# A change to a kernel

A Trainium2 kernel in raw Bass. Each change is traced through the code before it is run; then its result is given, and at the end why.

## The inputs

From the reference program:

~~~python
kernel_name = 'mk_gnn_resnorm_d4_gnn_r32_a93b61'
~~~

The reference program's inputs, by name, type and shape:

~~~text
x: float32 [3125, 256]
src: int32 [50000]
dst: int32 [50000]
edge_attr_50: float32 [50000, 50]
edge_type_2: int32 [50000]
edge_weight: float32 [50000]
L1_gnn_query: float32 [64, 256]
L1_gnn_gate_w1: float32 [512, 256]
L1_gnn_gate_b1: float32 [256]
L1_gnn_gate_w2: float32 [256, 256]
L1_gnn_gate_b2: float32 [256]
L1_gnn_W1: float32 [2, 768, 512]
L1_gnn_q1: float32 [512, 4]
L1_gnn_k1: float32 [512, 4]
L1_gnn_b1: float32 [512]
L1_gnn_W2: float32 [2, 512, 512]
L1_gnn_q2: float32 [512, 4]
L1_gnn_k2: float32 [512, 4]
L1_gnn_b2: float32 [512]
L1_gnn_W3: float32 [2, 512, 128]
L1_gnn_q3: float32 [128, 1]
L1_gnn_k3: float32 [128, 1]
L1_gnn_b3: float32 [128]
L1_gnn_proj_w: float32 [128, 256]
L1_gnn_proj_b: float32 [256]
L2_gnn_aw_W: float32 [256, 256]
L2_gnn_aw_b: float32 [256]
L2_gnn_m1_W: float32 [50, 256]
L2_gnn_m1_b: float32 [256]
L2_gnn_m2_W: float32 [256, 256]
L2_gnn_m2_b: float32 [256]
L2_gnn_o1_W: float32 [256, 256]
L2_gnn_o1_b: float32 [256]
L2_gnn_o2_W: float32 [256, 256]
L2_gnn_o2_b: float32 [256]
L3_gnn_W: float32 [256, 256]
L3_gnn_b: float32 [256]
~~~

## The kernel

This version passes the check below. Parts that the changes do not touch are left out, as marked.

~~~python
from contextlib import ExitStack
import numpy as np
import concourse.bass as bass
from concourse import mybir
F32 = mybir.dt.float32
I32 = mybir.dt.int32
ALU = mybir.AluOpType
ACT = mybir.ActivationFunctionType
AX = mybir.AxisListType
N, E, D = 3125, 50000, 256
P = 125
NT, ET = N // P, E // P
EC = 100
NEC = ET // EC
# ... lines 15 to 18 left out
G = 4
NG = NCH // G
STAGES = NG + 2
NCOL = (STAGES + 2) * G
LV = 6
U = 16
HF = 4
Q4 = U // HF
STEPS = ET + NT - 1
KS = -(-STEPS // U) * U
NODE_SHIFT = 0.5 / P - 0.5
T = 12
# ... lines 31 to 36 stand in the diff
BIG = 1.0e30
def host_constants():
    t = np.arange(R) % K
    masks = np.zeros((128, LV + 1, G, 128), np.float32)
    for lv in range(LV):
        b = t // (1 << lv)
        masks[:, lv] = ((b[:, None] + 1 == b[None, :]) & (b[None, :] % 2 == 1))[:, None, :]
    ident = np.eye(128, dtype=np.float32)
    masks[:, LV] = ident[:, None, :]
# ... lines 46 to 52 left out
    return dict(c_masks=masks, c_heads=heads, c_ident=ident, c_iota=np.ascontiguousarray(iota), c_column=column, c_tri=tri,
                c_low=np.ascontiguousarray(tri.T))
# ... lines 55 to 64 left out
    def sb(self, name, shape, dt=F32):
        return self.ctx.enter_context(self.nc.sbuf_tensor(f"{self.phase}_{name}_sb", shape, dt))
    def ps(self, name, shape=(128, 512)):
        return self.ctx.enter_context(self.nc.psum_tensor(f"{self.phase}_{name}_ps", list(shape), F32))
    def sem(self, name):
        self.sems.append(self.nc.alloc_semaphore(f"{self.phase}_{name}"))
        return self.sems[-1]
EP, EF = 125, 400
SUBS = 4
WIN = 8
NF = 4
BATCH, NBATCH = 25, 5
SPLIT = 13
def layer0_list(nc, mem, dr, col, turns):
# ... lines 79 to 87 left out
    offset, total, first = mem.sb("offset", [EP, 1]), mem.sb("total", [EP, 1]), mem.sb("first", [EP, 1])
# ... lines 89 to 93 left out
    NTB = BATCH * SUBS
# ... lines 95 to 105 left out
     packed, added, rho_made, rho_turned, rho_copied, stored) = (mem.sem(n) for n in (
         "landed", "angles", "sines", "ranked", "counted", "wins", "win_made", "plane_made", "turned", "copied",
         "dve_picked", "packed", "added", "rho_made", "rho_turned", "rho_copied", "stored"))
    vec = nc.vector
    half_rows = (SPLIT, BATCH - SPLIT)
    def pick_tiles(b):
        at = b * NTB
# ... lines 113 to 320 left out
    masks = mem.sb("masks", [128, LV + 1, G, 128])
# ... lines 322 to 344 left out
    vec = nc.vector
# ... lines 346 to 357 left out
            def load(group, q):
                rows = dr["rho"].rearrange("c r -> (c r)")[bass.ds(group * (G * R), G * R)]
                sp.dma_start(rb[q][:].rearrange("p g r -> p (g r)"), rows.partition_broadcast(128)).then_inc(
                    (sems["rb_in0"], sems["rb_in1"])[q], 16)
# ... lines 362 to 571 left out
    shape = [EC, NEC, P]
# ... lines 573 to 576 left out
    k["etile"] = mem.sb("k_etile", [1, KS + U], I32)
# ... lines 578 to 584 left out
    k["first"] = mem.sb("k_first", [EC, NEC], I32)
# ... lines 586 to 589 left out
    shape = [EC, NEC, P]
# ... lines 591 to 598 left out
    f = {n: mem.sb("f_" + n, shape) for n in ints}
# ... lines 600 to 617 left out
    landed, floats, counted, placed = (mem.sem("o_" + n) for n in ("landed", "floats", "counted", "placed"))
    stored, back, turned, copied = (mem.sem("o_" + n) for n in ("stored", "back", "turned", "copied"))
    member, summed, taken, cosine = (mem.sem("o_" + n) for n in ("member", "summed", "taken", "cosine"))
    local, ends_made, dl_turned, dl_copied, masked, mask_out = (mem.sem("o_" + n) for n in (
        "local", "ends_made", "dl_turned", "dl_copied", "masked", "mask_out"))
    vec = nc.vector
# ... lines 624 to 663 left out
            vec.memset(keep["etile"][:], 0)
# ... lines 665 to 669 left out
            vec.tensor_copy(keep["first"][:], f["dst"][:, :, 0])
# ... lines 671 to 763 left out
                    vec.tensor_copy(keep["etile"][0:1, 0:KS], ps[0:1, :]).then_inc(taken, 1)
# ... lines 765 to 873 left out
    return dict(pr=projection_buffers(mem, 6, 512, 4), gw1=mem.sb("gw1", [128, 4, D]), gw2=mem.sb("gw2", [128, 2, D]),
                gb1=mem.sb("gb1", [128, 2]), gb2=mem.sb("gb2", [128, 2]), gc=mem.sb("gc", [128, 2]),
                qc=mem.sb("qc", [128, 2]), qb=mem.sb("qb", [128, 2, P]), xb=mem.sb("xb", [P, 2, 512]),
                kb=mem.sb("kb", [P, 2, 8]))
def source_order(nc, mem, dr, keep, gate):
    src, tile, lane = mem.sb("src", [P, ET]), mem.sb("tile", [P, ET]), mem.sb("lane", [P, ET])
    hot, running = mem.sb("hot", [P, NT, ET]), mem.sb("running", [P, NT, ET])
    before, count, base = mem.sb("before", [P, NT]), mem.sb("count", [P, NT]), mem.sb("base", [P, NT])
    place, step = mem.sb("place", [P, ET]), mem.sb("step", [P, ET])
# ... lines 883 to 887 left out
    landed, blanked, cleared, counted, totals, spread, started, passed, listed = (mem.sem(n) for n in (
        "landed", "blanked", "cleared", "counted", "totals", "spread", "begun", "passed", "listed"))
# ... lines 890 to 892 left out
    vec, mm, pr = nc.vector, nc.tensor.matmul, gate["pr"]
# ... lines 894 to 1020 left out
def group_edges(nc, pool, dr, keep, tiles, sem):
    for t in tiles:
        nc.gpsimd.indirect_dma_start(
            out=dr["grouped"], out_offset=bass.IndirectOffsetOnAxis(ap=keep["place"][:, t:t + 1], axis=0),
            in_=keep["value"][:, t, :], in_offset=None).then_inc(sem, 16)
def put_queries(nc, qe, keep, t, qsb, sem):
    nc.gpsimd.indirect_dma_start(
        out=qe, out_offset=bass.IndirectOffsetOnAxis(ap=keep["q_row"][:, t:t + 1], axis=0),
        in_=qsb[:, t].rearrange("p r h -> p (r h)"), in_offset=None).then_inc(sem, 16)
def node_tiles(nc, keep, first, count):
    _, tiles = nc.values_load_multi_w_load_instructions(keep["nk"][0:1, bass.ds(first, count)], engines=(mybir.EngineType.DVE,),
                                                        min_val=0, max_val=NT - 1)
    return tiles
def part_tiles(nc, keep, s, engine):
    parts = T // HF
# ... lines 1036 to 1048 stand in the diff
    first = mem.sb("first", [EC, NEC, 2, H])
    flat = agg[0:EC].rearrange("p t f -> p (t f)")
# ... lines 1051 to 1054 left out
    mk = mem.sb("mk", [HT, 3, MW])
    sel = mem.sb("sel", [P, 1, T // HF, HF, P])
# ... lines 1057 to 1059 left out
    hot = mem.sb("hot", [H4, 8 + T])
# ... lines 1061 to 1074 left out
    (landed, held, first_in, edge_in, spread, q_summed, q_taken, blank, cleared) = (nm(n) for n in (
        "landed", "held", "first_in", "edge_in", "spread", "q_summed", "q_taken", "blank", "cleared"))
    cut_made, cut_out = nm("cut_made"), [nm(f"cut_out{p}") for p in range(T // HF)]
    x_in, m_in = [nm(f"x{q}") for q in range(3)], [nm(f"m{q}") for q in range(3)]
    (scored, score_turned, ends_made, ends_listed, carried, carry_turned, ready, exped, grown_made, weights_turned,
     weights_made, mask_used, parted, acted, summed, added) = (nm(n) for n in (
         "scored", "score_turned", "ends_made", "ends_listed", "carried", "carry_turned", "ready", "exped", "grown_made",
# ... lines 1082 to 1087 stand in the diff
            for c in range(NEC):
                nc.gpsimd.indirect_dma_start(
                    out=first[:, c].rearrange("p r h -> p (r h)"), out_offset=None, in_=q_table,
                    in_offset=bass.IndirectOffsetOnAxis(ap=keep["first"][:, c:c + 1], axis=0)).then_inc(first_in, 16)
            for step in range(STEPS):
                q, j = step // T % 3, step % T
                if step >= 3 * T and step % HF == 0:
                    pool.wait_ge(summed, step - 2 * T + HF)
                nc.gpsimd.indirect_dma_start(
                    out=gx[:, q, j, :], out_offset=None, in_=table, in_offset=bass.IndirectOffsetOnAxis(
                        ap=keep["row_step"][:, step:step + 1], axis=0)).then_inc(x_in[q], 16)
        @block.sync
        def _(sp):
# ... lines 1101 to 1105 left out
            sp.dma_start(hot[:], dr["c_heads"]).then_inc(landed, 16)
            for q in range(3):
                sp.dma_start(mk[:, q, :], dr["masks"][q, 0:HT, :]).then_inc(m_in[q], 16)
# ... lines 1109 to 1131 stand in the diff
        def _(act):
            def weights(s):
                act.wait_ge(ready, s + 1)
                nc.scalar.activation(wexp[:], dw[:], ACT.Exp).then_inc(exped, 1)
            def scale(s, q):
                act.wait_ge(weights_made, s + 1)
                for j in range(T):
                    for h in range(H - 1 if j < shared * HF else H):
# ... lines 1140 to 1145 stand in the diff
                nc.scalar.copy(qs[:, :, h], psw[h % 2][0:P, 0:KS]).then_inc(q_taken, 1)
# ... lines 1147 to 1160 stand in the diff
                pe.wait_ge(scored, s + 1)
                pe.nop().then_inc(held, 1)
                nc.tensor.transpose(pst[0:HT, 0:P], al[:].rearrange("p h t -> p (h t)"), ident[0:P, 0:P]).then_inc(
                    score_turned, 1)
            def list_ends(s):
                pe.wait_ge(ends_made, s + 1)
                pe.nop().then_inc(held, 1)
                for n in range(2):
                    last = mm(psc[0:H, n * T:n * T + T], lhs[:, n, :], hot[0:HT, 8:8 + T], start=True, stop=True)
# ... lines 1170 to 1215 left out
            list_ends(0)
# ... lines 1217 to 1223 stand in the diff
                    with pe.If(tiles[p] < NT):
                        sums(s, q, p, True)
                    with pe.If(tiles[p] > NT - 1):
                        sums(s, q, p, False)
                    if ahead:
                        if p == 0:
                            list_ends(s + 1)
                        elif p == 1:
# ... lines 1232 to 1244 stand in the diff
            vec.memset(ones[:], 1.0)
# ... lines 1246 to 1253 stand in the diff
            for c in range(NEC):
                vec.tensor_copy(qedge[c][:, 0], first[:, c])
# ... lines 1256 to 1347 left out
            def grow_and_add(n, tile, steps):
                dve.wait_ge(summed, n + steps + T)
                here = agg[:, bass.ds(tile, 1), 0:F].rearrange("p o f -> p (o f)")
                for h in range(H):
                    at, inside = h * (W + 1), h % (H // banks) * (W + 1)
# ... lines 1353 to 1356 left out
            def add_part(s, p, firsts):
# ... lines 1358 to 1363 left out
                with dve.If(firsts[p] > NT - 1):
                    tiles = node_tiles(nc, keep, n, HF)
                    for j in range(HF):
                        if p or j:
# ... lines 1368 to 1374 stand in the diff
                hot_nodes(s, 1)
                firsts = last_head(s, q, 1, loads=True)
# ... lines 1377 to 1387 stand in the diff
                    grow(s + 1)
                    hot_nodes(s + 1, 0)
                add_part(s, 2, firsts)
                if ahead:
                    take_weights(s + 1, nxt)
                    last_head(s + 1, nxt, 0)
            score(0, 0, 1)
            spread_in_tiles(0, 0, 1)
            spread_over_tiles(0)
            shift(0, 0)
            score(1, 1, 1)
            grow(0)
            hot_nodes(0, 0)
# ... lines 1401 to 1411 stand in the diff
    return dict(stats=mem.sb("stats", [P, 6]), mv=mem.sb("mv", [P, 2]), var=mem.sb("var", [P, 1]),
# ... lines 1413 to 1415 left out
    vec = nc.vector
# ... lines 1417 to 1426 left out
    vec = nc.vector
# ... lines 1428 to 1433 left out
    return dict(blocks=blocks, width=width, heads=heads, outs=outs,
                w=mem.sb("w", [128, blocks, 2, width]), wt=mem.sb("wt", [128, outs, 2, blocks * 128]),
                qk=mem.sb("qk", [128, outs, 2, heads]), wk=mem.sb("wk", [128, blocks, 2, 2 * heads]),
                psx=[mem.ps(f"x{r}") for r in range(2)], psk=mem.ps("k"))
# ... lines 1438 to 1458 left out
def table_row(pr, xsb, r):
    H, W = pr["heads"], pr["width"] // pr["heads"]
# ... lines 1461 to 1464 left out
def nodes_gate(nc, mem, dr, keep, mt, gate):
    LAST, GN, RING = len(GROUPS) - 1, 4, 3
# ... lines 1467 to 1485 left out
    vec, mm = nc.vector, nc.tensor.matmul
    HALVES = [(g, GROUPS[g][a:a + 2]) for g in range(LAST + 1) for a in range(0, len(GROUPS[g]), 2)]
# ... lines 1488 to 1563 left out
            def turn(k):
                g, some = HALVES[k]
                pe.wait_ge(xt_in[g % 2], 16 * (g // 2 + 1))
                if k:
                    pe.wait_ge(y_taken, k)
                for j, t in enumerate(some):
                    at = (t - GROUPS[g].start) * P
                    for b in range(2):
                        last = mm(psy[0:P, j, :], xt[:, g % 2, b, at:at + P], mt[:, b, :], start=(b == 0), stop=(b == 1))
                last.then_inc(y_made, 1)
# ... lines 1574 to 1647 left out
            def hidden(g):
                n = len(GROUPS[g]) * P
                act.wait_ge(gh_made, g + 1)
                for o in range(2):
                    last = nc.scalar.activation(ght[:, o, 0:n], psg[:, o, 0:n], ACT.Relu, bias=gc[:, o:o + 1])
                last.then_inc(ght_made, 1)
# ... lines 1654 to 1690 left out
            def scale(g):
                dve.wait_ge(rsd_made, g + 1)
                for t in GROUPS[g]:
                    last = vec.tensor_scalar(xn[:, t, :], xn[:, t, :], mv[:, t, 0:1], rsd[:, t:t + 1], ALU.subtract, ALU.mult)
                last.then_inc(x1_made, 1)
# ... lines 1696 to 1741 left out
    F, H = width, heads
# ... lines 1743 to 1758 left out
    vec, mm = nc.vector, nc.tensor.matmul
# ... lines 1760 to 1795 left out
            def turn(t):
                pe.wait_ge(raw_made, t + 1)
                if t >= 2:
                    pe.wait_ge(ht_made, t - 1)
                for b in range(4):
                    last = nc.tensor.transpose(pst[t % 2][:, b * P:b * P + P], raw[:, t % RAW, 128 * b:128 * b + 128],
                                               ident[0:P, 0:P])
                last.then_inc(turned, 1)
# ... lines 1804 to 1922 left out
def nodes_mix(nc, mem, dr, keep, agg):
# ... lines 1924 to 1935 left out
    psu, psh, psi = mem.ps("u", [128, 2, 512]), mem.ps("h", [128, GN, D]), mem.ps("i")
# ... lines 1937 to 1940 left out
    x_in, grouped = mem.sem("x_in"), mem.sem("grouped")
    h2_out = [mem.sem(f"h2_out{q}") for q in range(2)]
    vec, mm = nc.vector, nc.tensor.matmul
# ... lines 1944 to 1947 left out
    with nc.Block() as block:
# ... lines 1949 to 1994 left out
            def turn(g):
                pe.wait_ge(raw_made, g + 1)
                if g:
                    pe.wait_ge(ht_made, g)
                for j in range(len(GROUPS[g])):
                    last = nc.tensor.transpose(pst[:, j * P:j * P + P], raw[:, g % 2, j, :], ident[0:P, 0:P])
                last.then_inc(turned, 1)
                keep_warm()
# ... lines 2003 to 2063 left out
        def _(dve):
# ... lines 2065 to 2110 left out
            def scale(g):
                dve.wait_ge(rsd_made, g + 1)
                for t in GROUPS[g]:
                    last = vec.tensor_scalar(xa[:, t, :], xb[:, t, :], mv[:, t, 0:1], rsd[:, t:t + 1], ALU.subtract, ALU.mult)
                last.then_inc(x2_made, 1)
# ... lines 2116 to 2119 left out
            for g in range(LAST + 2):
# ... lines 2121 to 2131 left out
                if g:
# ... lines 2133 to 2202 stand in the diff
                pe.wait_ge(h1_made, n + 1)
                if not isinstance(n, int) or n:
                    pe.wait_ge(f2_made, n)
                for j in range(HF):
# ... lines 2207 to 2229 stand in the diff
                for x, lg, _ in parts:
                    nc.scalar.activation(lg[:], x, ACT.Abs)
                act.drain()
                for x, lg, _ in parts:
                    nc.scalar.activation(lg[:], lg[:], ACT.Exp, scale=-1.0)
# ... lines 2235 to 2305 stand in the diff
    stats, mv = mem.sb("stats", [P, NT, 6]), mem.sb("mv", [P, NT, 2])
    w1, w2, w3 = (mem.sb(n, [128, 2, D]) for n in ("w1", "w2", "w3"))
    b1, half = mem.sb("b1", [128, 2]), mem.sb("half", [128, 1])
    b2, b3 = mem.sb("b2", [P, D]), mem.sb("b3", [P, D])
    ident = mem.sb("ident", [128, 128])
    at, lg, f1, h1 = (mem.sb(n, [128, 2, GN * P]) for n in ("at", "lg", "f1", "h1"))
    x3t, hs = mem.sb("x3t", [128, 2, GN * P]), mem.sb("hs", [P, 2, GN, D + 1])
    xr = mem.sb("xr", [P, NT, D])
    psa, psf = mem.ps("a", [128, 2, 512]), mem.ps("f", [128, 2, 512])
    pso, psh = mem.ps("o", [128, GN, D]), mem.ps("h", [128, GN, D])
    (landed, powered, blank, turned, at_made, hid, log_made, f1_made, h1_made, o_made, o_taken, var_made, rsd_made, x3_made,
     x3_turned, x3t_made, table, h3_made, x3_out, x_in) = (mem.sem(n) for n in (
# ... lines 2318 to 2321 left out
    vec, mm = nc.vector, nc.tensor.matmul
# ... lines 2323 to 2361 left out
            def turn(g):
                if g:
                    pe.wait_ge(at_made, g)
                if g >= 4:
                    pe.wait_ge(x3t_made, g - 3)
                for j, t in enumerate(GROUPS[g]):
                    for b in range(2):
                        last = nc.tensor.transpose(psa[:, b, j * P:j * P + P], agg[:, t, 128 * b:128 * b + 128], ident[0:P, 0:P])
                last.then_inc(turned, 1)
            def hidden(g):
                n = len(GROUPS[g]) * P
                pe.wait_ge(at_made, g + 1)
                if g:
                    pe.wait_ge(f1_made, g)
                for o in range(2):
                    for b in range(2):
                        last = mm(psf[:, o, 0:n], w1[:, b, 128 * o:128 * o + 128], at[:, b, 0:n], start=(b == 0), stop=(b == 1))
                last.then_inc(hid, 1)
# ... lines 2380 to 2430 left out
            def log(g):
                n = len(GROUPS[g]) * P
                act.wait_ge(f1_made, g + 1)
                nc.scalar.activation(lg[:, :, 0:n], f1[:, :, 0:n], ACT.Abs)
                act.drain()
                nc.scalar.activation(lg[:, :, 0:n], lg[:, :, 0:n], ACT.Exp, scale=-1.0)
                act.drain()
                nc.scalar.activation(lg[:, :, 0:n], lg[:, :, 0:n], ACT.Ln, scale=0.5, bias=half[:]).then_inc(log_made, 1)
# ... lines 2439 to 2488 left out
            def scale(g):
                dve.wait_ge(rsd_made, g + 1)
                for t in GROUPS[g]:
                    last = vec.tensor_scalar(xr[:, t, :], xr[:, t, :], mv[:, t, 0:1], rsd[:, t:t + 1], ALU.subtract, ALU.mult)
                last.then_inc(x3_made, 1)
# ... lines 2494 to 2517 left out
def source_mean(nc, mem, dr, keep, agg):
    W, RING = D + 1, 4
    HALVES = STEPS // HF
    TURNS, LEFT = divmod(HALVES, RING)
    gx = mem.sb("gx", [P, RING, HF, W])
    grouped = mem.sb("grouped", [P, KS, 2], I32)
    lane, sel = mem.sb("lane", [P, KS]), mem.sb("sel", [P, 2, HF, P])
# ... lines 2525 to 2529 left out
    listed, landed, x3_in, sel_made, summed, added, var_made, root_made, made, done = (mem.sem(n) for n in (
        "listed", "landed", "x3_in", "sel_made", "summed", "added", "var_made", "root_made", "made", "done"))
    x_in = [mem.sem(f"x{q}") for q in range(RING)]
    vec = nc.vector
# ... lines 2534 to 2536 left out
    with nc.Block() as block:
# ... lines 2538 to 2578 left out
        def _(dve):
# ... lines 2580 to 2627 left out
            for t in range(NT):
                last = vec.tensor_scalar(res[:, t, :], x3[:, t, :], mv[:, t, 0:1], root[:, t:t + 1], ALU.subtract, ALU.mult)
                if t % GROUP == GROUP - 1:
                    last.then_inc(made, 1)
def build(nc, dr):
    for name, shape in (("rho", (NCOL, R)), ("ends", (ET,)), ("masks", (NS, H4, MW)), ("x0", (N, D)), ("x1", (N, D)),
                        ("x2", (N, D)), ("x3", (N, D)), ("xw", (2 * N, 520)), ("xw1", (2 * N, 130)), ("q", (N, 8)),
# ... lines 2635 to 2640 stand in the diff
# ... lines 2641 to 2650 left out
        keep = edge_lists(keeper)
# ... lines 2652 to 2661 left out
        agg = keeper.sb("agg", [P, NT + 1, 516])
# ... lines 2663 to 2696 left out
    dr = {n: nc.dram_tensor("in_" + n, a.shape, mybir.dt.from_np(a.dtype), kind="ExternalInput").ap()
          for n, a in arrays.items()}
# ... lines 2699 to 2702 left out
~~~

## The check

Each version is built for the chip and then run in the instruction-level simulator with its race detector on. The run must end, and the outputs must be finite and agree with the reference within bounds. A version can fail by a data race, a semaphore race, a deadlock, NaN or inf, wrong values, a read of memory that it has not written, or a refusal by the build. The simulator fills memory that was never written with NaN and refuses most reads of bytes that still belong to an earlier tile. The race detector takes semaphore waits and drains, with what follows from them, as order. Queue order serves between TensorE's matmuls and transposes, except in the row-tile case below; on another engine it does not order a compute instruction's write after an earlier compute instruction's read, whatever the distance. It also counts as data races, when nothing orders them, two engines on one PSUM bank and 32-partition quadrant, reads included; two matmuls from different row tiles of one tiling mode into one bank and quadrant; and two Pool instructions in which different Q7 cores both read or both write the same 16 partitions, the cores being counted from each operand's start partition. A wait on an engine's compute instruction covers its earlier compute instructions. Most reads of SBUF or PSUM bytes last written under another tensor's name are refused, padding included.

## Change 1, to the kernel above

~~~diff
--- before.py
+++ after.py
@@ -31,6 +31,8 @@
 NS = KS // T
 H4 = 4 * T
 MW = 4 * P + 1
+PAIRS = STEPS // 8 * 2
+PEEL = 6
 TWO_PI_HI, TWO_PI_LO = 6.28125, 0.0019353071795864769
 ROUND = 12582912.0
 PI_SAFE = 3.1415925
@@ -1036,13 +1038,103 @@
     _, values = nc.values_load_multi_w_load_instructions(
         keep["part"][:].rearrange("o s p -> o (s p)")[:, bass.ds(s * parts, parts)], engines=(engine,), min_val=0, max_val=NT)
     return values
+FRING = 6
+ROUND_PAIRS = 3 * PEEL
+def filter_buffers(mem):
+    P2 = 2 * P
+    fl = dict(ea=mem.sb("f_ea", [64, 3, P2]), m1=mem.sb("f_m1", [64, D]), m2=mem.sb("f_m2", [128, 2, D]), mb=mem.sb("f_mb", [P, D]),
+              half=mem.sb("f_half", [128, 1]), lgh=[mem.sb(f"f_lgh{q}", [128, 2 * P2]) for q in range(2)],
+              h1=[mem.sb(f"f_h{q}", [128, 2 * P2]) for q in range(2)], lgf=[mem.sb(f"f_lgf{q}", [P, 2 * D]) for q in range(2)],
+              f2=[mem.sb(f"f_f{q}", [P, 2 * D]) for q in range(FRING)], psh=[mem.ps(f"f_h{q}") for q in range(2)],
+              psf=mem.ps("f_f"))
+    fl.update({n: mem.sem("f_" + n) for n in ("landed", "ea_free", "hid", "log1", "h1_made", "filt", "f2_made", "log2", "f_made")})
+    fl["e_in"] = [mem.sem(f"f_e{q}") for q in range(3)]
+    fl["out"] = [mem.sem(f"f_out{q}") for q in range(FRING)]
+    return fl
+def pair_runs(i, c):
+    return not isinstance(i, int) or 0 <= c < PAIRS
+def filter_weights(sp, fl, dr):
+    sp.dma_start(fl["m1"][0:50, :], dr["L2_gnn_m1_W"]).then_inc(fl["landed"], 16)
+    sp.dma_start(fl["m1"][50:51, :], dr["L2_gnn_m1_b"].rearrange("(o c) -> o c", o=1)).then_inc(fl["landed"], 16)
+    sp.dma_start(fl["m2"][:], dr["L2_gnn_m2_W"].rearrange("(b p) o -> p b o", p=128)).then_inc(fl["landed"], 16)
+    sp.dma_start(fl["mb"][:], dr["L2_gnn_m2_b"].partition_broadcast(P)).then_inc(fl["landed"], 16)
+def filter_load(nc, sp, fl, dr, keep, i, c):
+    if pair_runs(i, c):
+        if c >= 3:
+            sp.wait_ge(fl["hid"], i * ROUND_PAIRS + c - 2)
+        first = i * (4 * ROUND_PAIRS) + c // 2 * 8 + 4 + c % 2 * 2
+        for j in range(2):
+            tile = sp.value_load(keep["etile"][0:1, bass.ds(first + j, 1)], min_val=0, max_val=ET - 1)
+            sp.dma_start(fl["ea"][0:50, c % 3, j * P:(j + 1) * P], dr["ea_t"][:, bass.ds(tile * P, P)]).then_inc(fl["e_in"][c % 3], 16)
+def filter_store(sp, fl, dr, i, c):
+    if pair_runs(i, c):
+        sp.wait_ge(fl["f_made"], i * ROUND_PAIRS + c + 1)
+        sp.dma_start(dr["wf"][:, bass.ds((i * ROUND_PAIRS + c) * (2 * D), 2 * D)], fl["f2"][c % FRING][:]).then_inc(
+            fl["out"][c % FRING], 16)
+def filter_products(nc, pe, fl, i, c):
+    mm, P2 = nc.tensor.matmul, 2 * P
+    if pair_runs(i, c):
+        pe.wait_ge(fl["e_in"][c % 3], i * (32 * ROUND_PAIRS // 3) + 32 * (c // 3 + 1))
+        if c >= 2:
+            pe.wait_ge(fl["h1_made"], i * ROUND_PAIRS + c - 1)
+        for o in range(2):
+            last = mm(fl["psh"][c % 2][:, o * P2:(o + 1) * P2], fl["m1"][0:51, 128 * o:128 * o + 128], fl["ea"][0:51, c % 3, :],
+                      start=True, stop=True)
+        last.then_inc(fl["hid"], 1)
+    u = c - 2
+    if pair_runs(i, u):
+        pe.wait_ge(fl["h1_made"], i * ROUND_PAIRS + u + 1)
+        if u >= 1:
+            pe.wait_ge(fl["f2_made"], i * ROUND_PAIRS + u)
+        for j in range(2):
+            for b in range(2):
+                last = mm(fl["psf"][0:P, j * D:(j + 1) * D], fl["h1"][u % 2][:, b * P2 + j * P:b * P2 + j * P + P], fl["m2"][:, b, :],
+                          start=(b == 0), stop=(b == 1))
+        last.then_inc(fl["filt"], 1)
+def filter_logs(nc, act, fl, i, c):
+    parts = []
+    if pair_runs(i, c):
+        act.wait_ge(fl["hid"], i * ROUND_PAIRS + c + 1)
+        parts.append((fl["psh"][c % 2][:, 0:4 * P], fl["lgh"][c % 2], fl["log1"]))
+    u = c - 3
+    if pair_runs(i, u):
+        act.wait_ge(fl["f2_made"], i * ROUND_PAIRS + u + 1)
+        parts.append((fl["f2"][u % FRING][:], fl["lgf"][u % 2], fl["log2"]))
+    for x, lg, _ in parts:
+        nc.scalar.activation(lg[:], x, ACT.Abs)
+    act.drain()
+    for _, lg, _ in parts:
+        nc.scalar.activation(lg[:], lg[:], ACT.Exp, scale=-1.0)
+    act.drain()
+    for _, lg, made in parts:
+        nc.scalar.activation(lg[:], lg[:], ACT.Ln, scale=0.5, bias=fl["half"][0:lg.shape[0], :]).then_inc(made, 1)
+def filter_sides(nc, dve, fl, i, c):
+    vec = nc.vector
+    u = c - 1
+    if pair_runs(i, u):
+        dve.wait_ge(fl["log1"], i * ROUND_PAIRS + u + 1)
+        if u >= 2:
+            dve.wait_ge(fl["filt"], i * ROUND_PAIRS + u - 1)
+        vec.scalar_tensor_tensor(fl["h1"][u % 2][:], fl["psh"][u % 2][:, 0:4 * P], 0.0, fl["lgh"][u % 2][:], ALU.max,
+                                 ALU.add).then_inc(fl["h1_made"], 1)
+    u = c - 4
+    if pair_runs(i, u):
+        dve.wait_ge(fl["log2"], i * ROUND_PAIRS + u + 1)
+        here = fl["f2"][u % FRING][:]
+        vec.scalar_tensor_tensor(here, here, 0.0, fl["lgf"][u % 2][:], ALU.max, ALU.add).then_inc(fl["f_made"], 1)
+    u = c - 2
+    if pair_runs(i, u):
+        dve.wait_ge(fl["filt"], i * ROUND_PAIRS + u + 1)
+        if u >= FRING:
+            dve.wait_ge(fl["out"][u % FRING], i * (16 * ROUND_PAIRS // FRING) + 16 * (u // FRING))
+        vec.tensor_tensor(fl["f2"][u % FRING][:].rearrange("p (j f) -> p j f", j=2), fl["psf"][0:P, :].rearrange("p (j f) -> p j f", j=2),
+                          fl["mb"][:].unsqueeze(1).broadcast_to([P, 2, D]), ALU.add).then_inc(fl["f2_made"], 1)
 def attention(nc, mem, dr, keep, agg, heads, width, layer):
     H, W = heads, width // heads
     F, HT, PART = H * (W + 1), heads * T, P * 2 * heads
     table, q_table, qe = (dr[n if H == 4 else n + "1"] for n in ("xw", "q", "qe"))
     shared = 2 if H == 4 else 0
     banks = 2 if H == 4 else 1
-    turn = 6 if H == 4 else 3
     BF = F // banks
     gx = mem.sb("gx", [P, 3, T, F + H])
     qs = mem.sb("qs", [P, KS, H])
@@ -1082,6 +1174,7 @@
          "weights_turned", "weights_made", "mask_used", "parted", "acted", "summed", "added"))
     vec, mm = nc.vector, nc.tensor.matmul
     PARTS = T // HF
+    fl = filter_buffers(mem) if H == 1 else None
     with nc.Block() as block:
         @block.gpsimd
         def _(pool):
@@ -1109,23 +1202,41 @@
             edges = qe[0:E, :].rearrange("(c p l) s -> c p (l s)", p=EC, l=P)
             for c in range(NEC):
                 sp.dma_start(flat[:, c * PART:(c + 1) * PART], edges[c]).then_inc(edge_in, 16)
-            def store_cuts(s):
+            def next_mask(s, q):
+                sp.wait_ge(mask_used, s + 1)
+                sp.dma_start(mk[:, q, :], dr["masks"][bass.ds(s + 3, 1), 0:HT, :].rearrange(
+                    "o p c -> p (o c)")).then_inc(m_in[q], 16)
+            def block_with_filters(s, q, i, c, last=False):
                 for p in range(PARTS):
+                    filter_load(nc, sp, fl, dr, keep, i, c + p + 2)
+                    filter_store(sp, fl, dr, i, c + p - 5)
                     sp.wait_ge(cut_made, s * PARTS + p + 1)
                     sp.dma_start(dr["hots"][:, bass.ds((s * T + p * HF) * P, HF * P)], cuts[:, p].rearrange("p j n -> p (j n)")).then_inc(
                         cut_out[p], 16)
-            with sp.Fori(0, NS // 3 - 1) as i:
-                for q in range(3):
-                    sp.wait_ge(mask_used, 3 * i + q + 1)
-                    sp.dma_start(mk[:, q, :], dr["masks"][bass.ds(3 * i + q + 3, 1), 0:HT, :].rearrange(
-                        "o p c -> p (o c)")).then_inc(m_in[q], 16)
-                    if H == 1:
-                        store_cuts(3 * i + q)
+                    if p == 0 and not last:
+                        next_mask(s, q)
             if H == 1:
-                for s in range(NS - 3, NS):
-                    store_cuts(s)
+                filter_weights(sp, fl, dr)
+                sp.wait_ge(fl["ea_free"], 1)
+                for c in range(2):
+                    filter_load(nc, sp, fl, dr, keep, 0, c)
+                for s in range(PEEL):
+                    block_with_filters(s, s % 3, 0, 3 * s)
+                with sp.Fori(0, NS // PEEL - 2) as i:
+                    for q in range(PEEL):
+                        block_with_filters(i * PEEL + PEEL + q, q % 3, i, 3 * (PEEL + q))
+                for s in range(NS - PEEL, NS):
+                    block_with_filters(s, s % 3, 0, 3 * s, s + 3 >= NS)
+                for c in range(3 * NS, PAIRS + 5):
+                    filter_store(sp, fl, dr, 0, c - 5)
                 for p in range(PARTS):
                     sp.wait_ge(cut_out[p], 16 * (NS + 1))
+                for q in range(FRING):
+                    sp.wait_ge(fl["out"][q], 16 * len(range(q, PAIRS, FRING)))
+            else:
+                with sp.Fori(0, NS // 3 - 1) as i:
+                    for q in range(3):
+                        next_mask(3 * i + q, q)
             for q in range(3):
                 sp.wait_ge(m_in[q], 16 * (NS // 3))
         @block.scalar
@@ -1140,6 +1251,15 @@
                         here = gx[:, q, j, h * (W + 1):(h + 1) * (W + 1)]
                         last = nc.scalar.activation(here, here, ACT.Copy, scale=wt[q][:, h, j:j + 1])
                     last.then_inc(acted, 1)
+            def block_with_filters(s, q, i, c, last=False):
+                scale(s, q)
+                filter_logs(nc, act, fl, i, c)
+                filter_logs(nc, act, fl, i, c + 1)
+                if not last:
+                    weights(s + 1)
+                filter_logs(nc, act, fl, i, c + 2)
+            if H == 1:
+                nc.scalar.preload_act_table_set("natural_log_exp_and_others")
             act.wait_ge(blank, 1)
             for h in range(H):
                 act.wait_ge(q_summed, h + 1)
@@ -1147,14 +1267,25 @@
             nc.scalar.activation(agg[:, 0:spread_tiles, 0:F], zero[:].unsqueeze(2).broadcast_to([P, spread_tiles, F]),
                                  ACT.Copy).then_inc(cleared, 1)
             weights(0)
-            with act.Fori(0, NS // 3 - 1) as i:
+            if H == 1:
+                for s in range(PEEL):
+                    block_with_filters(s, s % 3, 0, 3 * s)
+                with act.Fori(0, NS // PEEL - 2) as i:
+                    for q in range(PEEL):
+                        block_with_filters(i * PEEL + PEEL + q, q % 3, i, 3 * (PEEL + q))
+                for s in range(NS - PEEL, NS):
+                    block_with_filters(s, s % 3, 0, 3 * s, s == NS - 1)
+                for c in range(3 * NS, PAIRS + 3):
+                    filter_logs(nc, act, fl, 0, c)
+            else:
+                with act.Fori(0, NS // 3 - 1) as i:
+                    for q in range(3):
+                        scale(3 * i + q, q)
+                        weights(3 * i + q + 1)
                 for q in range(3):
-                    scale(3 * i + q, q)
-                    weights(3 * i + q + 1)
-            for q in range(3):
-                scale(NS - 3 + q, q)
-                if q < 2:
-                    weights(NS - 2 + q)
+                    scale(NS - 3 + q, q)
+                    if q < 2:
+                        weights(NS - 2 + q)
         @block.tensor
         def _(pe):
             def turn_scores(s):
@@ -1217,7 +1348,7 @@
             turn_carry(0)
             turn_weights(0, 0)
             turn_scores(1)
-            def block_of(s, q, ahead):
+            def block_of(s, q, ahead, filters=None):
                 tiles = part_tiles(nc, keep, s, mybir.EngineType.PE)
                 for p in range(PARTS):
                     pe.wait_ge(parted, s * PARTS + p + 1)
@@ -1232,13 +1363,27 @@
                             turn_carry(s + 1)
                         else:
                             turn_weights(s + 1, (q + 1) % 3)
+                    if filters is not None:
+                        filter_products(nc, pe, fl, filters[0], filters[1] + p)
                 if ahead > 1:
                     turn_scores(s + 2)
-            with pe.Fori(0, NS // 3 - 1) as i:
+            if H == 1:
+                pe.wait_ge(fl["landed"], 16 * 4)
+                for s in range(PEEL):
+                    block_of(s, s % 3, 2, (0, 3 * s))
+                with pe.Fori(0, NS // PEEL - 2) as i:
+                    for q in range(PEEL):
+                        block_of(i * PEEL + PEEL + q, q % 3, 2, (i, 3 * (PEEL + q)))
+                for s in range(NS - PEEL, NS):
+                    block_of(s, s % 3, min(2, NS - 1 - s), (0, 3 * s))
+                for c in range(3 * NS, PAIRS + 2):
+                    filter_products(nc, pe, fl, 0, c)
+            else:
+                with pe.Fori(0, NS // 3 - 1) as i:
+                    for q in range(3):
+                        block_of(3 * i + q, q, 2)
                 for q in range(3):
-                    block_of(3 * i + q, q, 2)
-            for q in range(3):
-                block_of(NS - 3 + q, q, 2 - q)
+                    block_of(NS - 3 + q, q, 2 - q)
         @block.vector
         def _(dve):
             dve.wait_ge(landed, 48)
@@ -1246,8 +1391,13 @@
             vec.memset(zero[:], 0.0)
             vec.memset(state_f[:, 0:1], -BIG)
             vec.memset(state_b[:], -BIG)
+            if H == 1:
+                vec.memset(fl["ea"][:], 1.0)
+                vec.memset(fl["half"][:], 0.5)
             dve.drain()
             dve.nop().then_inc(blank, 1)
+            if H == 1:
+                dve.nop().then_inc(fl["ea_free"], 1)
             vec.memset(agg[:, spread_tiles:NT + 1, 0:F], 0.0)
             dve.wait_ge(first_in, 16 * NEC)
             dve.wait_ge(edge_in, 16 * NEC)
@@ -1368,7 +1518,10 @@
                             add(n + j, (p + j) % 3, tiles[j], 1)
                         else:
                             grow_and_add(n, tiles[0], 1)
-            def block_of(s, i, q, ahead):
+            def block_of(s, i, q, ahead, filters=None):
+                def filter_part(p):
+                    if filters is not None:
+                        filter_sides(nc, dve, fl, filters[0], filters[1] + p)
                 nxt, later = (q + 1) % 3, (q + 2) % 3
                 if ahead:
                     spread_in_tiles(s + 1, nxt, i + (q + 1) // 3 + 1)
@@ -1377,11 +1530,14 @@
                 add_part(s, 0, firsts)
                 if ahead:
                     spread_over_tiles(s + 1)
+                filter_part(0)
                 hot_nodes(s, 2)
                 last_head(s, q, 2)
                 add_part(s, 1, firsts)
                 if ahead:
                     shift(s + 1, nxt)
+                filter_part(1)
+                filter_part(2)
                 if ahead > 1:
                     score(s + 2, later, i + (q + 2) // 3 + 1)
                 if ahead:
@@ -1401,11 +1557,23 @@
             take_weights(0, 0)
             last_head(0, 0, 0)
             dve.wait_ge(cleared, 1)
-            with dve.Fori(0, NS // turn - 1) as i:
-                for q in range(turn):
-                    block_of(turn * i + q, i * (turn // 3) + q // 3, q % 3, 2)
-            for s in range(NS - turn, NS):
-                block_of(s, s // 3, s % 3, min(2, NS - 1 - s))
+            if H == 1:
+                dve.wait_ge(fl["landed"], 16 * 4)
+                for s in range(PEEL):
+                    block_of(s, s // 3, s % 3, 2, (0, 3 * s))
+                with dve.Fori(0, NS // PEEL - 2) as i:
+                    for q in range(PEEL):
+                        block_of(i * PEEL + PEEL + q, i * (PEEL // 3) + (PEEL + q) // 3, q % 3, 2, (i, 3 * (PEEL + q)))
+                for s in range(NS - PEEL, NS):
+                    block_of(s, s // 3, s % 3, min(2, NS - 1 - s), (0, 3 * s))
+                for c in range(3 * NS, PAIRS + 4):
+                    filter_sides(nc, dve, fl, 0, c)
+            else:
+                with dve.Fori(0, NS // PEEL - 1) as i:
+                    for q in range(PEEL):
+                        block_of(PEEL * i + q, i * (PEEL // 3) + q // 3, q % 3, 2)
+                for s in range(NS - PEEL, NS):
+                    block_of(s, s // 3, s % 3, min(2, NS - 1 - s))
 def rows(ap, t, base=0):
     return ap[bass.ds(t * P + base, P), :]
 def norm_buffers(mem):
@@ -2133,70 +2301,90 @@
                     take_table(g - 1)
 def filter_sum(nc, mem, dr, keep, agg):
     C4 = HF * P
-    gx = mem.sb("gx", [P, 2, HF, D])
+    gx = mem.sb("gx", [P, 4, HF, D])
     ea = mem.sb("ea", [64, 2, HF, P])
     m1, m2, mb = mem.sb("m1", [64, D]), mem.sb("m2", [128, 2, D]), mem.sb("mb", [P, D])
     half = mem.sb("half", [128, 1])
     lg1, h1 = ([mem.sb(f"{n}{q}", [128, 2, C4]) for q in range(2)] for n in ("lg1", "h1"))
-    f2, lg2 = ([mem.sb(f"{n}{q}", [P, HF, D]) for q in range(2)] for n in ("f2", "lg2"))
-    ms = mem.sb("ms", [P, HF, D])
-    sel = mem.sb("sel", [P, 2, HF, P])
-    ps1, ps2, ps3 = [mem.ps(f"1{q}", [128, 2, 512]) for q in range(2)], mem.ps("2", [128, HF, D]), mem.ps("3", [128, HF, D])
+    f2, lg2, wf = ([mem.sb(f"{n}{q}", [P, HF, D]) for q in range(2)] for n in ("f2", "lg2", "wf"))
+    ms = [mem.sb(f"ms{k}", [P, HF, D]) for k in range(2)]
+    sel = mem.sb("sel", [P, 2, 2 * HF, P])
+    ps1, ps2, ps3 = mem.ps("1", [128, 2, 512]), mem.ps("2", [128, HF, D]), [mem.ps(f"3{k}", [128, HF, D]) for k in range(2)]
     (landed, used, ea_free, hid, log1_made, h1_made, filt, f2_made, log2_made, ms_made,
      summed, added) = (mem.sem(n) for n in (
          "landed", "used", "ea_free", "hid", "log1_made", "h1_made", "filt",
          "f2_made", "log2_made", "ms_made", "summed", "added"))
-    x_in, e_in, hot_in = ([mem.sem(f"{n}{q}") for q in range(2)] for n in ("x", "e", "hot"))
+    x_in = [mem.sem(f"x{q}") for q in range(4)]
+    e_in, hot_in, w_in = ([mem.sem(f"{n}{q}") for q in range(2)] for n in ("e", "hot", "w"))
     vec, mm = nc.vector, nc.tensor.matmul
-    TURNS, U2 = STEPS // (2 * HF), 2 * HF
+    U2 = 2 * HF
+    TURNS = STEPS // U2
+    LOOPS = (TURNS - 5) // 2
+    def turns_of(engine, turn):
+        with engine.Fori(0, LOOPS) as i:
+            for q in range(2):
+                turn(2 * i + q, i, q)
+        for n in range(2 * LOOPS, TURNS):
+            turn(n, n // 2, n % 2)
+    def runs(n, ahead):
+        return not isinstance(n, int) or n + ahead < TURNS
     with nc.Block() as block:
         @block.gpsimd
         def _(pool):
             pool.wait_ge(landed, 16 * 4)
             for step in range(STEPS):
-                j, q = step % HF, step // HF % 2
-                if j == 0:
-                    pool.wait_ge(used, step // HF + 1)
+                j, n = step % HF, step // HF
+                if j == 0 and n >= 4:
+                    pool.wait_ge(used, n - 3)
                 nc.gpsimd.indirect_dma_start(
-                    out=gx[:, q, j, :], out_offset=None, in_=dr["h2"], in_offset=bass.IndirectOffsetOnAxis(
-                        ap=keep["src_step"][:, step:step + 1], axis=0)).then_inc(x_in[q], 16)
+                    out=gx[:, n % 4, j, :], out_offset=None, in_=dr["h2"], in_offset=bass.IndirectOffsetOnAxis(
+                        ap=keep["src_step"][:, step:step + 1], axis=0)).then_inc(x_in[n % 4], 16)
         @block.sync
         def _(sp):
             sp.dma_start(m1[0:50, :], dr["L2_gnn_m1_W"]).then_inc(landed, 16)
             sp.dma_start(m1[50:51, :], dr["L2_gnn_m1_b"].rearrange("(o c) -> o c", o=1)).then_inc(landed, 16)
             sp.dma_start(m2[:], dr["L2_gnn_m2_W"].rearrange("(b p) o -> p b o", p=128)).then_inc(landed, 16)
             sp.dma_start(mb[:], dr["L2_gnn_m2_b"].partition_broadcast(P)).then_inc(landed, 16)
-            def load(first, q):
+            def load(n, q):
                 for j in range(HF):
-                    tile = sp.value_load(keep["etile"][0:1, bass.ds(first + j, 1)], min_val=0, max_val=ET - 1)
+                    tile = sp.value_load(keep["etile"][0:1, bass.ds(n * U2 + j, 1)], min_val=0, max_val=ET - 1)
                     sp.dma_start(ea[0:50, q, j, :], dr["ea_t"][:, bass.ds(tile * P, P)]).then_inc(e_in[q], 16)
             def load_hots(n, q):
-                sp.dma_start(sel[:, q].rearrange("p j n -> p (j n)"), dr["hots"][:, bass.ds(n * (HF * P), HF * P)]).then_inc(
+                sp.dma_start(sel[:, q].rearrange("p j n -> p (j n)"), dr["hots"][:, bass.ds(n * (U2 * P), U2 * P)]).then_inc(
                     hot_in[q], 16)
+            def load_made(n, q):
+                sp.dma_start(wf[q][:].rearrange("p j f -> p (j f)"), dr["wf"][:, bass.ds(n * (HF * D), HF * D)]).then_inc(w_in[q], 16)
+            def turn(n, i, q):
+                if runs(n, 4):
+                    sp.wait_ge(hid, n + 3)
+                    load(n + 4, q)
+                if runs(n, 2):
+                    sp.wait_ge(ms_made, 2 * n + 2)
+                    load_made(n + 2, q)
+                    sp.wait_ge(summed, 2 * n + 2)
+                    load_hots(n + 2, q)
             sp.wait_ge(ea_free, 1)
-            for n in range(5):
-                if n >= 2:
-                    sp.wait_ge(hid, n - 1)
-                load(n * HF, n % 2)
-                if n < 2:
-                    load_hots(n, n)
-            with sp.Fori(0, TURNS - 1) as i:
-                for q in range(2):
-                    sp.wait_ge(hid, 2 * i + q + 4)
-                    load(i * U2 + (q + 5) * HF, 1 - q)
-                    sp.wait_ge(summed, 2 * i + q + 1)
-                    load_hots(2 * i + q + 2, q)
+            for n in range(2):
+                load(n, n)
+            for n in range(2):
+                load_made(n, n)
+                load_hots(n, n)
+            for n in range(2, 4):
+                sp.wait_ge(hid, n - 1)
+                load(n, n % 2)
+            turns_of(sp, turn)
             for q in range(2):
-                sp.wait_ge(e_in[q], 16 * HF * (TURNS + 2 - q))
-                sp.wait_ge(hot_in[q], 16 * TURNS)
+                sp.wait_ge(e_in[q], 16 * HF * len(range(q, TURNS, 2)))
+                sp.wait_ge(hot_in[q], 16 * len(range(q, TURNS, 2)))
+                sp.wait_ge(w_in[q], 16 * len(range(q, TURNS, 2)))
         @block.tensor
         def _(pe):
-            def hidden(n, q, landings):
-                pe.wait_ge(e_in[q], landings)
-                if not isinstance(n, int) or n > 1:
-                    pe.wait_ge(h1_made, n - 1)
+            def hidden(n, i, q):
+                pe.wait_ge(e_in[q], i * (16 * HF) + 16 * HF)
+                if not isinstance(n, int) or n:
+                    pe.wait_ge(h1_made, n)
                 for o in range(2):
-                    last = mm(ps1[q][:, o, 0:C4], m1[0:51, 128 * o:128 * o + 128],
+                    last = mm(ps1[:, o, 0:C4], m1[0:51, 128 * o:128 * o + 128],
                               ea[0:51, q].rearrange("p j e -> p (j e)"), start=True, stop=True)
                 last.then_inc(hid, 1)
             def filters(n, q):
@@ -2207,23 +2395,27 @@
                     for b in range(2):
                         last = mm(ps2[0:P, j, :], h1[q][:, b, j * P:j * P + P], m2[:, b, :], start=(b == 0), stop=(b == 1))
                 last.then_inc(filt, 1)
+            def turn(n, i, q):
+                if runs(n, 2):
+                    filters(n + 2, q)
+                for k in range(2):
+                    pe.wait_ge(ms_made, 2 * n + k + 1)
+                    pe.wait_ge(added, 2 * n + k + 1)
+                    if not k:
+                        pe.wait_ge(hot_in[q], i * 16 + 16)
+                    for j in range(HF):
+                        last = mm(ps3[k][0:P, j, :], sel[:, q, k * HF + j, :], ms[k][:, j, :], start=True, stop=True)
+                    last.then_inc(summed, 1)
+                if runs(n, 4):
+                    hidden(n + 4, i + 2, q)
             pe.wait_ge(landed, 16 * 4)
-            hidden(0, 0, 16 * HF)
-            hidden(1, 1, 16 * HF)
+            hidden(0, 0, 0)
+            hidden(1, 0, 1)
             filters(0, 0)
-            hidden(2, 0, 32 * HF)
+            hidden(2, 1, 0)
             filters(1, 1)
-            with pe.Fori(0, TURNS) as i:
-                for q in range(2):
-                    n = 2 * i + q
-                    hidden(n + 3, 1 - q, (i + 2 + q) * (16 * HF))
-                    filters(n + 2, q)
-                    pe.wait_ge(ms_made, n + 1)
-                    pe.wait_ge(added, n + 1)
-                    pe.wait_ge(hot_in[q], i * 16 + 16)
-                    for j in range(HF):
-                        last = mm(ps3[0:P, j, :], sel[:, q, j, :], ms[:, j, :], start=True, stop=True)
-                    last.then_inc(summed, 1)
+            hidden(3, 1, 1)
+            turns_of(pe, turn)
         @block.scalar
         def _(act):
             def log(parts):
@@ -2235,71 +2427,86 @@
                 act.drain()
                 for x, lg, made in parts[::-1]:
                     nc.scalar.activation(lg[:], lg[:], ACT.Ln, scale=0.5, bias=half[0:lg.shape[0], :]).then_inc(made, 1)
-            hidden = [(ps1[q][:, :, 0:C4], lg1[q], log1_made) for q in range(2)]
+            hidden = [(ps1[:, :, 0:C4], lg1[q], log1_made) for q in range(2)]
             filters = [(f2[q][:], lg2[q], log2_made) for q in range(2)]
+            def turn(n, i, q):
+                parts = []
+                if runs(n, 1):
+                    act.wait_ge(f2_made, n + 2)
+                    parts.append(filters[1 - q])
+                if runs(n, 3):
+                    act.wait_ge(hid, n + 4)
+                    parts.append(hidden[1 - q])
+                log(parts)
             nc.scalar.preload_act_table_set("natural_log_exp_and_others")
             act.wait_ge(ea_free, 1)
             act.wait_ge(hid, 1)
             log([hidden[0]])
             act.wait_ge(hid, 2)
             log([hidden[1]])
-            act.wait_ge(h1_made, 1)
+            act.wait_ge(f2_made, 1)
             act.wait_ge(hid, 3)
-            act.wait_ge(f2_made, 1)
             log([filters[0], hidden[0]])
-            with act.Fori(0, TURNS) as i:
-                for q in range(2):
-                    n = 2 * i + q
-                    act.wait_ge(h1_made, n + 2)
-                    act.wait_ge(hid, n + 4)
-                    act.wait_ge(f2_made, n + 2)
-                    log([filters[1 - q], hidden[1 - q]])
+            turns_of(act, turn)
         @block.vector
         def _(dve):
             def make_h1(n, q):
                 dve.wait_ge(log1_made, n + 1)
                 if not isinstance(n, int) or n >= 2:
                     dve.wait_ge(filt, n - 1)
-                vec.scalar_tensor_tensor(h1[q][:], ps1[q][:, :, 0:C4], 0.0, lg1[q][:], ALU.max, ALU.add).then_inc(h1_made, 1)
+                vec.scalar_tensor_tensor(h1[q][:], ps1[:, :, 0:C4], 0.0, lg1[q][:], ALU.max, ALU.add).then_inc(h1_made, 1)
             def make_f2(n, q):
                 dve.wait_ge(filt, n + 1)
                 vec.tensor_tensor(f2[q][:], ps2[0:P], mb[:].unsqueeze(1).broadcast_to([P, HF, D]), ALU.add).then_inc(
                     f2_made, 1)
+            def two_tiles(n, at):
+                return node_tiles(nc, keep, n * U2 + at, 2)
+            def turn(n, i, q):
+                dve.wait_ge(log2_made, n + 1)
+                vec.scalar_tensor_tensor(f2[q][:], f2[q][:], 0.0, lg2[q][:], ALU.max, ALU.add)
+                tiles = two_tiles(n, 0)
+                dve.drain()
+                dve.wait_ge(x_in[2 * q], (i + 1) * (16 * HF))
+                vec.tensor_tensor(ms[0][:], f2[q][:], gx[:, 2 * q], ALU.mult)
+                tiles += two_tiles(n, 2)
+                dve.drain()
+                dve.nop().then_inc(ms_made, 1)
+                dve.nop().then_inc(used, 1)
+                dve.wait_ge(x_in[2 * q + 1], (i + 1) * (16 * HF))
+                dve.wait_ge(w_in[q], (i + 1) * 16)
+                vec.tensor_tensor(ms[1][:], wf[q][:], gx[:, 2 * q + 1], ALU.mult)
+                tiles += two_tiles(n, 4)
+                dve.drain()
+                dve.nop().then_inc(ms_made, 1)
+                dve.nop().then_inc(used, 1)
+                if runs(n, 2):
+                    make_f2(n + 2, q)
+                tiles += two_tiles(n, 6)
+                if runs(n, 3):
+                    make_h1(n + 3, 1 - q)
+                for k in range(2):
+                    dve.wait_ge(summed, 2 * n + k + 1)
+                    for j in range(HF):
+                        here = agg[:, bass.ds(tiles[k * HF + j], 1), 0:D].rearrange("p o f -> p (o f)")
+                        vec.tensor_tensor(here, ps3[k][0:P, j, :], here, ALU.add)
+                        dve.drain()
+                    dve.nop().then_inc(added, 1)
             for q in range(2):
                 vec.memset(ea[:, q], 1.0)
             vec.memset(half[:], 0.5)
             for t in range(0, NT + 1, 13):
                 vec.memset(agg[:, t:t + 13, 0:D], 0.0)
             dve.drain()
-            for sem in (ea_free, added, used, used):
-                dve.nop().then_inc(sem, 1)
+            dve.nop().then_inc(ea_free, 1)
+            for k in range(2):
+                dve.nop().then_inc(added, 1)
             dve.wait_ge(landed, 16 * 4)
             make_h1(0, 0)
             make_h1(1, 1)
             make_f2(0, 0)
             make_h1(2, 0)
             make_f2(1, 1)
-            with dve.Fori(0, TURNS) as i:
-                for q in range(2):
-                    n = 2 * i + q
-                    dve.wait_ge(log2_made, n + 1)
-                    vec.scalar_tensor_tensor(f2[q][:], f2[q][:], 0.0, lg2[q][:], ALU.max, ALU.add)
-                    tiles = node_tiles(nc, keep, i * U2 + q * HF, HF // 2)
-                    dve.drain()
-                    dve.wait_ge(x_in[q], (i + 1) * (16 * HF))
-                    vec.tensor_tensor(ms[:], f2[q][:], gx[:, q], ALU.mult)
-                    tiles += node_tiles(nc, keep, i * U2 + q * HF + HF // 2, HF // 2)
-                    dve.drain()
-                    dve.nop().then_inc(ms_made, 1)
-                    dve.nop().then_inc(used, 1)
-                    make_h1(n + 3, 1 - q)
-                    make_f2(n + 2, q)
-                    dve.wait_ge(summed, n + 1)
-                    for j in range(HF):
-                        here = agg[:, bass.ds(tiles[j], 1), 0:D].rearrange("p o f -> p (o f)")
-                        vec.tensor_tensor(here, ps3[0:P, j, :], here, ALU.add)
-                        dve.drain()
-                    dve.nop().then_inc(added, 1)
+            turns_of(dve, turn)
 def nodes_filter(nc, mem, dr, keep, agg):
     LAST, GN = len(GROUPS) - 1, 4
     var, rsd, power = mem.sb("var", [P, NT]), mem.sb("rsd", [P, NT]), mem.sb("power", [P, GN])
@@ -2635,6 +2842,7 @@
                         ("q1", (N, 2)), ("qe", (E + N, 8)), ("qe1", (E + N, 2)), ("h1", (N, 512)), ("h2", (N, D)),
                         ("h3", (N, D + 1))):
         dr[name] = nc.dram_tensor("scratch_" + name, shape, F32, kind="Internal").ap()
+    dr["wf"] = nc.dram_tensor("scratch_wf", (P, PAIRS * 2 * D), F32, kind="Internal").ap()
     dr["hots"] = nc.dram_tensor("scratch_hots", (P, KS * P), F32, kind="Internal").ap()
     dr["grouped"] = nc.dram_tensor("scratch_grouped", (P * KS, 2), I32, kind="Internal").ap()
     def phase(name):
~~~

### Trace

1. Hunks in order.
 - Constants: `PAIRS = STEPS // 8 * 2`, `PEEL = 6`. With STEPS = 424, KS = 432 and NS = 36, PAIRS = 106.
 - Filter helpers: three `f_ea` slots, two `psh` banks, one `psf` bank, six `f2` slots, 18 semaphores.
 - `attention`, sync queue: loads, stores and cut stores interleaved; masks through `next_mask`.
 - ScalarE: `filter_logs` between `scale` and `weights`, plus a table preload.
 - TensorE: `filter_products` at the end of each part.
 - VectorE: memsets of `ea` and `half`; `filter_part(0..2)` inside `block_of`.
 - `filter_sum`: half the filters come from `dr["wf"]`; `gx` has four slots; `ms` and `ps3` are doubled; `ps1` is single.
 - `build`: the `wf` DRAM tensor.

2. Trip counts. `Fori(0, NS // PEEL - 2)` gives i = 0..3, so s = 6..29, with 0..5 and 30..35 peeled. Loop pair numbers are `i*18 + c`. The largest load is 54 + 35 + 2 = 91, below 106, so `pair_runs` returning True in the loop is right. 18 divides by 2, 3 and 6, so the slots agree with the peeled code. Closed.

3. Load counts. Pair c reads list entries `c // 2 * 8 + 4 + c % 2 * 2`; pair 105 gives 422 and 423, inside KS + U. Slot reuse waits `hid >= c - 2`, the product of pair c-3. The PE wait `i*192 + 32*(c//3+1)` matches six pairs per slot per round at 32 each. Only one pair per slot is in flight, so the full increments are unambiguous.

4. Tails. Stores run to 107 - 5 = 102 in the blocks, and 103..105 come from `range(108, 111)`. Logs end at c = 108 (u = 105), products at 107 (u = 105), sides at 109 (u = 105). Complete.

5. First writers. `ea` is filled with 1.0 before the drain and `ea_free`; the loads wait `ea_free`, so row 50 holds ones. `half` precedes `blank`, on which ScalarE waits. `m1`, `m2` and `mb` sit behind `landed` 64 on PE and DVE.

6. Is a buffer overwritten early? `psh[c%2]` waits `h1_made >= c-1`, after DVE read pair c-2. `lgf[u%2]` is rewritten after `f2_made >= u+1`; in `filter_sides` the read of pair u-2's log comes before that `f2` instruction, so the wait covers it. `f2` slot u waits `out` at `16*(u//6)`, the store of pair u-6. `h1` waits `filt >= u-1`. The two accumulation groups in `psf` run one after the other, so the second group's start flag, which per the Trainium skill's PSUM page clears only bits of that bank, does no harm to the finished first group.

7. Does the same index wait across engines close a circle? Let n = 3s + p. PE at n produces `filt` for pair n-2. DVE at n waits for that same pair: `u = c - 2`, `dve.wait_ge(fl["filt"], ... + u + 1)`. So DVE index n cannot finish until PE index n has run, and PE index n stands after the part's own preparation call.

8. p = 0: PE runs `list_ends(s + 1)` first, waiting `ends_made`. DVE has called `spread_in_tiles(s + 1)` and `spread_over_tiles(s + 1)` ahead of `filter_part(0)`, and by its name the former prepares the ends. No circle appears there. p = 1: PE runs `turn_carry(s + 1)`; the spread and `shift(s + 1, nxt)` precede `filter_part(1)`. No circle there either.

9. p = 2: PE runs `turn_weights(s + 1, (q + 1) % 3)` and only then `filter_products`. DVE order is `filter_part(1)`, `filter_part(2)`, `score(s + 2 ...)`, then `grow(s + 1)`, `hot_nodes(s + 1, 0)`, `add_part(s, 2)`, `take_weights(s + 1)`. At s = 0, `filter_part(2)` has u = 0, which runs, and waits `filt >= 1`. That increment comes from PE index 2, behind `turn_weights(1, 1)`.

10. What does `turn_weights` need? Its body is among left-out lines 1170 to 1215. The semaphores are declared in chain order: `ready`, `exped`, `grown_made`, `weights_turned`, `weights_made`. `ready` feeds ScalarE's `weights`, which raises `exped`; `weights_made` feeds `scale`. By the names, `grow` raises `grown_made` and PE raises `weights_turned` after it. The printed ScalarE functions do not wait on `grown_made`, DVE would order its own work with a drain, and the sync queue has no use for it. `turn_weights` is the natural waiter. Then PE waits for `grow(1)`, DVE waits in `filter_part(2)` before `grow(1)`, and neither moves. If `turn_weights` waits only on `exped`, the circle is open, because ScalarE issues `weights(s + 1)` before `filter_logs(c + 2)`. The unseen body decides.

11. Other queues in the circle. The sync queue at n needs `hid` n (PE n-1) and `f_made` n-4 (DVE n-1), then `cut_made`; those precede it. `next_mask` runs through s = 32, giving 12 masks per slot, which agrees with the final wait.

12. `filter_sum`. TURNS = 53, LOOPS = 24, tail 48..52; the largest loop lookahead is 51. `gx` unit 2n lies in slot 2q, and `x_in` at 64 per use matches. Pool's `used >= n-3` frees unit n-4. PSUM is 2 + 2 + 4 = 8 banks. `ps3[k]` waits `added` 2n+k+1, with two initial increments. `ps1` single: `hidden(n)` waits `h1_made` n. PE `hidden(n+4)` follows the sums of turn n, while DVE's `make_h1(n+3)` precedes its `summed` waits, so no circle. `wf` columns reach 53*1024 = 106*512, the whole tensor and all of it written.

13. Space: about 33 KB per partition is added in the narrow attention and 24 KB in `filter_sum`. The totals cannot be formed from the printed lines, nor can attention's bank total with three more banks.

14. Forecast: the counts and buffer orders close. The strongest fault is the p = 2 order, where VectorE waits for a PE product queued behind the weight turn while `grow(s + 1)`, which that turn appears to need, comes later on VectorE. It would stop every schedule in the first block. A deadlock is forecast, with doubt left by the unseen body.

Verdict before the run: it deadlocks (chance of passing: 38 in 100).

### Result

The version deadlocked.

~~~text
DeadlockException: Deadlock detected!
simulate(): machine quiescent with 8 timeline(s) still parked — deadlock:
  Core 0: DVE waits for PE, PE waits for DVE.
  The program has branches, so an instruction said to be still to come may never run.
  Core 0: DVE is stuck at I-34675 (TensorTensor, kernel.py:1130): sum3_f_filt (Sem140) is 0 and must be >= 1. PE I-30882 (Matmult, kernel.py:1091) would add 1, but comes 8 instructions after I-30872, where PE is stuck; 51 more instructions would add to it.
  Core 0: PE is stuck at I-30872 (EventSemaphore, just before kernel.py:1315): sum3_a3_grown_made (Sem127) is 1 and must be >= 2. DVE I-34681 (TensorScalarPtr, kernel.py:1464) would add 1, but comes 4 instructions after I-34675, where DVE is stuck; 16 more instructions would add to it.
  Core 0: ACT is stuck at I-29869 (Activation, kernel.py:1104): sum3_f_hid (Sem137) is 2 and must be >= 3. PE I-30877 (Matmult, kernel.py:1081) would add 1, but comes 4 instructions after I-30872, where PE is stuck; 49 more instructions would add to it.
  Core 0: SP is stuck at I-27680 (TensorLoad, kernel.py:1067): sum3_f_hid (Sem137) is 2 and must be >= 3. PE I-30877 (Matmult, kernel.py:1081) would add 1, but comes 4 instructions after I-30872, where PE is stuck; 49 more instructions would add to it.
  Core 0: PL is stuck at I-26288 (RegisterMove, just before kernel.py:1189): sum3_a3_summed (Sem133) is 24 and must be >= 28. PE I-30919 (Matmult, kernel.py:1330) would add 1, but comes 20 instr
~~~

## Trying a fix

Step 10 found this fault: `sum3_f_filt` at 0 of 1 is DVE's wait in `filter_part(2)`; `sum3_a3_grown_made` at 1 of 2 is PE's in `turn_weights(1, 1)`. `filter_part(2)` must follow `grow(s + 1)`; parts 0 and 1 already follow what PE needs.

~~~diff
--- before.py
+++ after.py
@@ -1538,5 +1538,4 @@
                     shift(s + 1, nxt)
                 filter_part(1)
-                filter_part(2)
                 if ahead > 1:
                     score(s + 2, later, i + (q + 2) // 3 + 1)
@@ -1544,4 +1543,5 @@
                     grow(s + 1)
                     hot_nodes(s + 1, 0)
+                filter_part(2)
                 add_part(s, 2, firsts)
                 if ahead:
~~~

With c = 3s, `grow(s + 1)` needs ScalarE's `weights(s + 1)`, whose preceding logs need only products through c + 1 and the `f2` of pair c - 2, made in `filter_part(0)`. PE then passes the weight turn and raises `filt`. The call order of the filter stages, all counts and the space stay as they were. A left-out wait in `hot_nodes`, or a second fault in the new `filter_sum`, remains possible; its printed counts close. Chance of passing: 84 in 100.

The patched version deadlocked.

~~~text
DeadlockException: Deadlock detected!
simulate(): machine quiescent with 5 timeline(s) still parked — deadlock:
  Core 0: PE waits for DVE, DVE waits for PE.
  The program has branches, so an instruction said to be still to come may never run.
  Core 0: PE is stuck at I-31980 (RegisterAlu, just before kernel.py:1330): sum3_a3_added (Sem134) is 85 and must be >= 86. DVE I-36752 (TensorScalarPtr, kernel.py:1503) adds 4 on each pass of its loop, and DVE is stuck in that loop at I-37067; 179 more instructions would add to it.
  Core 0: DVE is stuck at I-37067 (RegisterAlu, just before kernel.py:1130): sum3_f_filt (Sem140) is 18 and must be >= 19. PE I-31853 (Matmult, kernel.py:1091) adds 1 on each pass of its loop, and PE is stuck in that loop at I-31980; 35 more instructions would add to it.
[cut]
~~~

### A second try, on top of the first

The first fault is gone, since the first block passes, but the patch stopped one call short. The message, cut after DVE, has DVE waiting for `sum3_f_filt` 19: pair 18, so `filter_part(2)` of s = 6. PE waits at kernel.py:1330, where `added` is 85 and must be 86. DVE has finished `add_part(6, 1)`, steps 0 to 79. In `add`, slot `(p + j) % 3` gives steps 80 and 83 one slot, so `sums(s, q, 2, False)` likely waits at step 83 for the add of step 80. That add is in `add_part(s, 2, firsts)`, still behind `filter_part(2)`, where the change had also put it. The filter stage must follow that call; `filter_part(0)` and `filter_part(1)` already follow `add_part` of their parts.

~~~diff
--- before.py
+++ after.py
@@ -1543,6 +1543,6 @@
                     grow(s + 1)
                     hot_nodes(s + 1, 0)
+                add_part(s, 2, firsts)
                 filter_part(2)
-                add_part(s, 2, firsts)
                 if ahead:
                     take_weights(s + 1, nxt)
~~~

PE can now finish the split part and the weight turn before VectorE asks for pair c of c = 3s. ScalarE's logs up to c + 2 need only earlier filter stages, and the next `scale` still follows `take_weights`. No count, buffer or filter order changes. What is left is a fault never reached, in the loop tails or in `filter_sum`, whose printed waits close on recount. Chance of passing: 86 in 100.

The patched version passed the check.

The run confirms that `filter_part(2)` after `add_part(s, 2, firsts)` closes both circles (not run on a chip). It cures the fault, gives up `filter_part(2)`'s early place, and keeps the rest of the change. Step 83's wait was a guess at left-out lines; the pass does not show it. "must follow" in both tries is too strong: by the printed order, `filter_products` ahead of each part's `sums` is another place, untested.

## Why change 1 failed

In two in-order queues, a wait must not stand ahead of work that its producer's queue needs before it can raise what is waited for. The rule follows from the code's order and the messages. Before the change, no `filt` wait stood ahead of `grow(s + 1)` or `add_part(s, 2, firsts)` on VectorE, and no `filter_products` stood behind what TensorE waits for there.

The second circle needs one more rule: a producer whose steps each take a slot of their own, with fewer slots than steps in a part, can finish that part only while its consumer empties slots. By the printed slot index `(p + j) % 3` and `HF` = 4 steps, a split part is likely such a case; the lines of `sums` that would show it are left out. The message shows only that TensorE, at part 2 of s = 6, needed one more `added` while VectorE stood before `add_part(s, 2, firsts)`. So the consumer may not first wait for anything that the producer issues after the part.

A chip would hang too (not run): the Trainium skill's page on hangs names unsatisfiable dependencies as a cause, and its PSUM page makes the VectorE queue strict FIFO.

The trace in hindsight. The forecast was right, by the true cause of the first stall. Step 9 decided it with the p = 2 order. Step 10 rested on left-out lines and on semaphore names, and the message confirms its guess. The trace missed the second circle: step 9 lists `add_part(s, 2)` behind `filter_part(2)`, but no step asks whether TensorE's `sums` of that part need it. Step 14's "strongest fault" was thus one of two at the same call.

Step 13 says "about 33 KB per partition"; the listed buffers sum to 3,000 + 1,024 + 2,048 + 1,024 + 4 + 4,000 + 4,000 + 4,096 + 12,288 = 31,484 bytes. The build accepted the space and the PSUM banks that step 13 left open. Step 8's ends wait also rested on a name; the patched version passed, so p = 0 and p = 1 did not stall. Its pass also bears out the tails of step 4 and the `filter_sum` order of step 12.

To carry over. When new cross-engine work is interleaved into two in-order streams, list for each insertion point everything its producer's queue must pass first, slots to be freed within the same part included, and check that the consumer's queue issues all of those releases that rest on it, directly or through another engine, before its new wait.
